# A change to a kernel

A Trainium2 kernel in raw Bass. Each change is traced through the code before it is run; then its result is given, and at the end why.

## The inputs

From the reference program:

~~~python
kernel_name = 'mk_conv_attn_hybrid_d4_conv_nchw512_r2_e3ce12'
~~~

The reference program's inputs, by name, type and shape:

~~~text
x: float32 [4, 256, 32, 32]
L0_conv_g_w: float32 [1, 256]
L0_conv_g_b: float32 [1]
L0_conv_theta_w: float32 [1, 256]
L0_conv_theta_b: float32 [1]
L0_conv_phi_w: float32 [1, 256]
L0_conv_phi_b: float32 [1]
L0_conv_w_w: float32 [256, 1]
L0_conv_w_b: float32 [256]
L0_conv_bn_gamma: float32 [256]
L0_conv_bn_beta: float32 [256]
L0_conv_bn_mean: float32 [256]
L0_conv_bn_var: float32 [256]
L0_conv_fc1_w: float32 [32, 256]
L0_conv_fc2_w: float32 [256, 32]
L1_conv_Wq: float32 [256, 256]
L1_conv_Wkv: float32 [512, 256]
L1_conv_Wo: float32 [256, 256]
L1_conv_bo: float32 [256]
L2_attn_ip_w: float32 [256, 256]
L2_attn_ip_b: float32 [256]
L2_attn_fw_ln_g: float32 [2, 256]
L2_attn_fw_ln_b: float32 [2, 256]
L2_attn_fw_slow_w: float32 [2, 776, 256]
L2_attn_fw_out_w: float32 [2, 256, 256]
L2_attn_ff_ln_g: float32 [256]
L2_attn_ff_ln_b: float32 [256]
L2_attn_ff_w1: float32 [1024, 256]
L2_attn_ff_b1: float32 [1024]
L2_attn_ff_w2: float32 [256, 1024]
L2_attn_ff_b2: float32 [256]
L2_ffn_input_patterns: float32 [1024, 256]
L2_ffn_process_input_weights: float32 [512, 1024]
L2_ffn_process_values: float32 [512, 128]
L2_ffn_output_input_weights: float32 [1024, 128]
L2_ffn_output_patterns: float32 [1024, 256]
L3_attn_w_qkv: float32 [256, 768]
L3_attn_conv_w: float32 [8, 8]
L3_attn_conv_b: float32 [8]
L3_attn_bn_gamma: float32 [8]
L3_attn_bn_beta: float32 [8]
L3_attn_w_out: float32 [256, 256]
L3_attn_b_out: float32 [256]
L3_ffn_w1: float32 [8, 256, 512]
L3_ffn_b1: float32 [8, 512]
L3_ffn_w2: float32 [8, 512, 256]
L3_ffn_b2: float32 [8, 256]
L3_ffn_wg: float32 [256, 8]
L3_ffn_bg: float32 [8]
~~~

## The kernel

This version passes the check below. Parts that the changes do not touch are left out, as marked.

~~~python
from contextlib import ExitStack
import concourse.bass as bass
from concourse import mybir
ALU = mybir.AluOpType
ACT = mybir.ActivationFunctionType
AX = mybir.AxisListType
F32 = mybir.dt.float32
P = 128
B, C, HW = 4, 256, 1024
T = B * HW
CH = C // P
GROUP = 512
NG = T // GROUP
TILE = 128
NT = T // TILE
HEADS, DH = 8, 32
# ... lines 17 to 22 left out
class Steps:
    def __init__(self, eng, sem):
        self.eng, self.sem, self.n = eng, sem, 0
    def clear(self):
        self.eng.sem_clear(self.sem)
        self.n = 0
    def mark(self, ins):
        ins.then_inc(self.sem, 1)
        self.n += 1
    def sync(self):
        self.eng.wait_ge(self.sem, self.n)
    def done(self, ins):
        ins.then_inc(self.sem, 1)
        self.n += 1
        self.eng.wait_ge(self.sem, self.n)
# ... lines 38 to 45 left out
        self.X = self.sb("X", [P, CH, T])
# ... lines 47 to 50 left out
        self.psum = ctx.enter_context(nc.psum_tensor("psum", [P, 8, 512], F32))
        self.bank = [self.psum[:, i, :] for i in range(8)]
    def sb(self, name, shape, ctx=None):
        return (ctx or self.ctx).enter_context(self.nc.sbuf_tensor(name, shape, F32))
# ... lines 55 to 58 left out
    def credit(eng, sem, n):
        eng.sem_inc(sem, n)
# ... lines 61 to 64 left out
    def const(self, name, lo=0, hi=P):
        return self.K[lo:hi, CONST[name], :]
# ... lines 67 to 86 left out
    nc, d, X = k.nc, k.d, k.X
# ... lines 88 to 90 left out
        sb = lambda n, s: k.sb(n, s, ctx)
# ... lines 92 to 107 left out
        st = sb("c_st", [P, CH, 2, 6])
# ... lines 109 to 119 left out
        s_w, s_map, s_th, s_pool, s_fc1, s_hid, s_fc2, s_exp, s_gst, s_gavg, s_gvar, s_gsd, s_pg, s_img = (
            k.sem("s_c_" + n) for n in "w map th pool fc1 hid fc2 exp gst gavg gvar gsd pg img".split())
        s_var, s_std, s_vps, s_vm, s_ops, s_om, s_dch = (
            k.sem("s_c_" + n) for n in "var std vps vm ops om dch".split())
        bank = k.bank
# ... lines 125 to 273 left out
def norm_stage(k, name, src, dst, gain=None, shift=None):
# ... lines 275 to 277 left out
        sq = k.sb(f"{name}_sq", [P, 2, CH, GROUP], ctx)
        var = k.sb(f"{name}_var", [P, 2, GROUP], ctx)
        rstd = k.sb(f"{name}_rstd", [P, 2, GROUP], ctx)
        s_mean, s_cen, s_sq, s_msq, s_var, s_std, s_dch = (
            k.sem(f"s_{name}_{n}") for n in "mean cen sq msq var std dch".split())
        bank = k.bank
# ... lines 284 to 345 left out
def dense_stage(k, name, w_dram, src, dst, bias=None, add=False):
# ... lines 347 to 349 left out
        s_w, s_mm, s_out = (k.sem(f"s_{name}_{n}") for n in "w mm out".split())
        bank = k.bank
# ... lines 352 to 384 left out
def ffn_stage(k, H, Y):
# ... lines 386 to 388 left out
    with ExitStack() as ctx:
# ... lines 390 to 393 left out
        s_w, s_up, s_relu, s_down, s_out = (k.sem(f"s_ff_{n}") for n in "w up relu down out".split())
        bank = k.bank
        with nc.Block() as block:
# ... lines 397 to 422 left out
            def _(act):
                act.wait_ge(s_w, 48)
                with act.Fori(0, NG // 2) as i:
                    for u in range(2):
                        for f in range(FT):
                            act.wait_ge(s_up, i * 2 * FT + u * FT + f + 1)
                            act.activation(hid[:, u, f, :], bank[f % 4][:, :], ACT.Relu,
                                           bias=b1[:, f:f + 1]).then_inc(s_relu, 1)
# ... lines 431 to 442 left out
def fast_weight_stage(k, layer, H):
# ... lines 444 to 446 left out
    QKN = 2 * C
    with ExitStack() as ctx:
        sb = lambda n, s: k.sb(f"{n_}_{n}", s, ctx)
# ... lines 450 to 465 left out
        keep = sb("keep", [P, NT])
# ... lines 467 to 472 left out
        bank = k.bank
# ... lines 474 to 477 left out
        rows = lambda c: slice(32 * c, 32 * c + 32)
        with nc.Block() as block:
# ... lines 480 to 488 left out
            def _(pe):
                def project(i):
                    pe.wait_ge(s_staged, i + 1)
                    for b, (lo, hi) in ((0, (0, QKN)), (3, (QKN, 3 * C + HEADS))):
                        for h in range(CH):
                            mm = pe.matmul(bank[b][:, 0:hi - lo], stage[:, h, :], w[:, h, lo:hi],
                                           start=(h == 0), stop=(h == CH - 1))
                    mm.then_inc(s_proj, 1)
                def turn(i, u):
                    pe.wait_ge(s_qk, i + 1)
                    for c in range(4):
                        pe.transpose(bank[2][:, P * c:P * c + P], qk[:, u, P * c:P * c + P], k.const("ident"))
                    for c in range(2):
                        mm = pe.transpose(bank[5][:, P * c:P * c + P], rhs[:, 1, P * c:P * c + P],
                                          k.const("ident"))
                    mm.then_inc(s_tr, 1)
# ... lines 505 to 528 left out
                def propagate(i, it):
                    for g in range(2):
# ... lines 531 to 535 left out
                        src = (rk if it else r0)[g]
# ... lines 537 to 638 left out
            def _(act):
                def exponentials(i):
                    act.wait_ge(s_dif, i + 1)
                    act.activation(ex[:, :], dif[:, :], ACT.Exp)
                    act.activation(eb[:, 0, :], bank[3][:, C:C + HEADS], ACT.Exp, scale=-1.0).then_inc(s_exp, 1)
                def turned(i, u):
                    act.wait_ge(s_tr, i + 1)
                    def split(per_head, src):
                        for j in range(HG):
                            last = act.activation(per_head[rows(j), :, j, :],
                                                  src[rows(j), :].rearrange("p (g t) -> p g t", g=2), ACT.Copy)
                        last.then_inc(s_trc, 1)
                    kt, bt, qt = bank[2][:, C:QKN], bank[5][:, 0:C], bank[2][:, 0:C]
# ... lines 652 to 683 left out
            def _(dve):
# ... lines 685 to 704 left out
                def masked(i, g):
                    dve.wait_ge(s_gram, i * 2 + g + 1)
                    L, Lt = (grid(bk(g)[:, :]) for bk in (BL, BT))
                    own.mark(dve.tensor_tensor(l8t[g][:, :, :], Lt, over("m8t"), ALU.mult))
                    own.mark(dve.tensor_tensor(l8[g][:, :, :], L, over("m8"), ALU.mult))
                    own.done(dve.tensor_tensor(loff[g][:, :, :], L, over("moff"), ALU.mult))
                    dve.tensor_tensor(z1[g][:, :, :], over("ident"), l8t[g][:, :, :],
                                      ALU.subtract).then_inc(s_l8, 1)
# ... lines 713 to 840 left out
def pattern_stage(k, H, unsure):
    nc, d = k.nc, k.d
    FAR = 2.0 ** 100
    N_IN, N_PROC, N_OUT, D_PV = 1024, 512, 1024, 128
    IN, PROC, OUT = (N_IN, 128, 4, 0), (N_PROC, 64, 4, 1), (N_OUT, 128, 5, 2)
    with ExitStack() as ctx:
        sb = lambda n, s: k.sb(f"pt_{n}", s, ctx)
# ... lines 848 to 869 left out
        bank, psum = k.bank, k.psum
        flat = lambda ap: ap.rearrange("p b n -> p (b n)")
        NR = NT // 4
        X, Y = 0, 2
# ... lines 874 to 877 left out
        with nc.Block() as block:
# ... lines 879 to 920 left out
            def _(pe):
# ... lines 922 to 929 left out
                def turn(v, u, job):
                    pe.wait_ge(s_k, job + 1)
                    pe.wait_ge(s_tc, job + 1)
                    for c in range(N_IN // P):
                        mm = pe.transpose(bank[2 + c // 4][:, P * (c % 4):P * (c % 4) + P],
                                          kept[:, v + u, P * c:P * c + P], k.const("ident"))
                    mm.then_inc(s_t, 1)
                    pe.wait_ge(s_tc, job + 2)
# ... lines 938 to 992 left out
            def _(act):
                def gelu(v, u, n, src, ready, at, sig):
                    act.wait_ge(ready, at)
                    act.activation(acts[:, v + u, 0:n], src, ACT.Gelu,
                                   accum_out=total[:, v + u:v + u + 1]).then_inc(sig, 1)
# ... lines 998 to 1006 left out
                def after_process(i, v, last):
                    for u in range(2):
                        act.wait_ge(s_top, 4 * i + v + u + 1)
                        act.activation(ex[:, u, :], acts[:, v + u, 0:N_PROC], ACT.Exp,
                                       bias=top[:, u:u + 1]).then_inc(s_ex, 1)
# ... lines 1012 to 1046 left out
            def _(dve):
# ... lines 1048 to 1052 left out
                def kth_largest(v, layer):
                    n, keep, counts, row = layer
# ... lines 1055 to 1095 left out
                    both(lambda u: dve.scalar_tensor_tensor(pick[:, u, :], num[:, 0, :], near[:, u, 0:1],
                                                            best[:, u, :], ALU.is_equal, ALU.mult,
                                                            accum_out=kth[:, u, 1:2]))
# ... lines 1099 to 1101 left out
                    both(lambda u: dve.scalar_tensor_tensor(eq7[:, u, :], num[:, 1, 0:7], near[:, u, 1:2],
                                                            eq7[:, u, :], ALU.is_equal, ALU.mult,
                                                            accum_out=sg[:, u, 4:5]))
# ... lines 1105 to 1114 left out
                def process(i, v):
                    for u in range(2):
                        dve.wait_ge(s_gp, 4 * i + v + u + 2)
                        dve.tensor_reduce(top[:, u:u + 1], acts[:, v + u, 0:N_PROC], AX.X, ALU.max,
                                          negate=True).then_inc(s_top, 1)
# ... lines 1120 to 1124 left out
                    both(lambda u: dve.scalar_tensor_tensor(side[:, u, 0:N_PROC], over[:, u, 0:N_PROC], 1.0,
                                                            ex[:, u, :], ALU.mult, ALU.mult,
                                                            accum_out=tot[:, u, 0:1]))
# ... lines 1128 to 1132 left out
                def round_(i, last=False):
# ... lines 1134 to 1144 left out
                    dve.wait_ge(s_k, 8 * i + (10 if not last else 8))
# ... lines 1146 to 1151 left out
                dve.wait_ge(s_k, 2)
# ... lines 1153 to 1159 left out
def unsure_stage(k, unsure, flag):
    nc = k.nc
    s_sum, s_flag = k.sem("s_us_sum"), k.sem("s_us_flag")
    with nc.Block() as block:
        @block.tensor
        def _(pe):
# ... lines 1166 to 1168 left out
            mm.then_inc(s_sum, 1)
        @block.vector
        def _(dve):
            dve.wait_ge(s_sum, 1)
# ... lines 1173 to 1175 left out
def search_stage(k, H):
    nc, d = k.nc, k.d
    TAKEN = -(2.0 ** 100)
    N_IN, N_PROC, N_OUT, D_PV = 1024, 512, 1024, 128
    K_IN, K_PROC, K_OUT = 128, 64, 128
    with ExitStack() as ctx:
        sb = lambda n, s: k.sb(f"ps_{n}", s, ctx)
# ... lines 1183 to 1191 left out
        ex = sb("ex", [P, N_PROC]); tot = sb("tot", [P, 2])
        agg = sb("agg", [P, TILE])
        (s_w, s_staged, s_a, s_g, s_k, s_t, s_tc, s_p, s_gp, s_top, s_ex, s_kp, s_tp, s_tpc, s_ag, s_agc,
         s_o, s_go, s_ko, s_to, s_toc, s_y, s_x, s_dch) = (k.sem(f"s_ps_{n}") for n in (
             "w staged a g k t tc p gp top ex kp tp tpc ag agc o go ko to toc y x dch").split())
        bank, psum = k.bank, k.psum
        with nc.Block() as block:
            @block.sync
            def _(sp):
                for to, n in ((w_in, "pt_in"), (w_proc, "pt_proc"), (w_val, "pt_val"), (w_out, "pt_out")):
                    sp.dma_start(to[:, :, :], d[n]).then_inc(s_w, 16)
                sp.dma_start(w_oi[:, :], d["pt_oi"]).then_inc(s_w, 16)
            @block.gpsimd
            def _(pool):
                with pool.Fori(0, NT) as i:
                    pool.wait_ge(s_a, i + 1)
                    pool.tensor_copy(stage[:, :, :], H[:, :, bass.ds(i * TILE, TILE)]).then_inc(s_staged, 1)
            @block.tensor
            def _(pe):
                pe.wait_ge(s_w, 80)
                k.credit(pe, s_a, 1)
                with pe.Fori(0, NT) as i:
# ... lines 1214 to 1219 left out
                    mm.then_inc(s_a, 1)
                    pe.wait_ge(s_k, i + 1)
# ... lines 1222 to 1224 left out
                    mm.then_inc(s_t, 1)
# ... lines 1226 to 1255 left out
            def _(act):
                flat = lambda ap: ap.rearrange("p b n -> p (b n)")
                k.credit(act, s_go, 1)
                with act.Fori(0, NT) as i:
                    act.wait_ge(s_a, i + 2)
                    act.activation(acts[:, :], flat(psum[:, 0:2, :]), ACT.Gelu).then_inc(s_g, 1)
                    act.wait_ge(s_t, i + 1)
                    act.activation(flat(keptT[:, :, :]), flat(psum[:, 2:4, :]), ACT.Copy).then_inc(s_tc, 1)
# ... lines 1264 to 1266 left out
                    act.activation(ex[:, :], acts[:, 0:N_PROC], ACT.Exp, bias=top[:, 0:1]).then_inc(s_ex, 1)
                    act.wait_ge(s_tp, i + 1)
                    act.activation(flat(keptT[:, 0:4, :]), bank[5], ACT.Copy).then_inc(s_tpc, 1)
                    act.wait_ge(s_ag, i + 1)
                    act.activation(agg[:, :], bank[6][:, 0:TILE], ACT.Copy).then_inc(s_agc, 1)
                    act.wait_ge(s_o, i + 1)
                    act.activation(acts[:, :], flat(psum[:, 0:2, :]), ACT.Gelu).then_inc(s_go, 1)
                    act.wait_ge(s_to, i + 1)
                    act.activation(flat(keptT[:, :, :]), flat(psum[:, 2:4, :]), ACT.Copy).then_inc(s_toc, 1)
            @block.vector
            def _(dve):
                own = Steps(dve, s_dch)
                def take(n, count, first=None):
                    own.done(dve.memset(best[:, :], 0.0))
                    for r in range(count // 8):
                        src = (left if r else acts)[:, 0:n]
# ... lines 1283 to 1286 left out
                with dve.Fori(0, NT) as i:
# ... lines 1288 to 1290 left out
                    dve.scalar_tensor_tensor(kept[:, :], left[:, :], TAKEN, acts[:, :], ALU.is_equal,
                                             ALU.mult).then_inc(s_k, 1)
# ... lines 1293 to 1295 left out
                    dve.wait_ge(s_ex, i + 1)
# ... lines 1297 to 1299 left out
                    dve.tensor_scalar(kept[:, 0:N_PROC], kept[:, 0:N_PROC], tot[:, 1:2], None,
                                      ALU.mult).then_inc(s_kp, 1)
                    dve.wait_ge(s_go, i + 2)
                    take(N_OUT, K_OUT)
                    dve.scalar_tensor_tensor(kept[:, :], left[:, :], TAKEN, acts[:, :], ALU.is_equal,
                                             ALU.mult).then_inc(s_ko, 1)
                    dve.wait_ge(s_y, i + 1)
                    dve.tensor_copy(H[:, :, bass.ds(i * TILE, TILE)],
                                    bank[7][:, 0:CH * TILE].rearrange("p (h t) -> p h t", h=CH)).then_inc(s_x, 1)
                dve.wait_ge(s_x, NT)
@stage
def head_mixing_stage(k, H):
    nc, d = k.nc, k.d
    QT_, QB = 16, 128
# ... lines 1314 to 1351 stand in the diff
                sp.dma_start(qmask[:, :, :], d["hm_qmask"]).then_inc(s_w, 16)
                sp.dma_start(cbcol[:, :], d["hm_cbcol"]).then_inc(s_w, 16)
# ... lines 1354 to 1439 stand in the diff
                                    g = 4 * o + j
# ... lines 1441 to 1559 stand in the diff
                cb = k.V[:, VEC["conv_b"], :]
                own.done(dve.tensor_scalar(st[:, 6, :], bank[1][:, 0:CH], 1.0 / (float(B) * HW * HW), None, ALU.mult))
                own.done(dve.tensor_tensor(st[:, 6, :], st[:, 6, :], cb, ALU.subtract))
                own.done(dve.scalar_tensor_tensor(st[:, 2, :], st[:, 1, :], -2.0, st[:, 6, :], ALU.mult, ALU.add))
                own.done(dve.tensor_tensor(st[:, 2, :], st[:, 2, :], st[:, 6, :], ALU.mult))
                own.done(dve.tensor_tensor(st[:, 2, :], st[:, 2, :], st[:, 0, :], ALU.add))
                dve.tensor_scalar(st[:, 3, :], st[:, 2, :], EPS, None, ALU.add).then_inc(s_var, 1)
                dve.wait_ge(s_sd, 1)
                own.done(dve.reciprocal(st[:, 5, :], st[:, 4, :]))
                own.done(dve.tensor_tensor(st[:, 5, :], st[:, 5, :], k.V[:, VEC["bn3_gamma"], :], ALU.mult))
                own.done(dve.scalar_tensor_tensor(st[:, 6, :], st[:, 6, :], -1.0, st[:, 5, :], ALU.mult, ALU.mult))
                own.done(dve.tensor_tensor(st[:, 6, :], st[:, 6, :], k.V[:, VEC["bn3_beta"], :], ALU.add))
                for h in range(CH):
                    own.done(dve.tensor_scalar(toff[:, h, :], vsum[:, :, h], st[:, 6, h:h + 1], None, ALU.mult))
# ... lines 1574 to 1579 left out
def expert_stage(k, H):
    nc, d, X = k.nc, k.d, k.X
    E, F = 8, 512
    FT = F // P
    with ExitStack() as ctx:
        sb = lambda n, s: k.sb(f"ex_{n}", s, ctx)
# ... lines 1586 to 1588 left out
        one = sb("one", [E, E, P])
# ... lines 1590 to 1595 left out
        (s_w, s_staged, s_lg, s_lgc, s_sub, s_exp, s_gate, s_gt, s_gtc, s_bc, s_up, s_relu, s_hid, s_down, s_out,
         s_dch) = (k.sem(f"s_ex_{n}") for n in names)
        bank = k.bank
        with nc.Block() as block:
            @block.sync
            def _(sp):
                for to, n in ((wg[:, :, :], "ex_wg"), (bg[:, :], "ex_bg"), (one[:, :, :], "ex_one"),
                              (b2[:, :], "ex_b2"), (b1[:, :, :], "ex_b1"), (w1[:, :, :, :], "ex_w1"),
                              (w2[:, :, :, :], "ex_w2")):
                    sp.dma_start(to, d[n]).then_inc(s_w, 16)
            @block.gpsimd
            def _(pool):
                with pool.Fori(0, NT) as i:
                    pool.wait_ge(s_lg, i + 1)
                    pool.tensor_copy(stage[:, :, :], H[:, :, bass.ds(i * TILE, TILE)]).then_inc(s_staged, 1)
# ... lines 1611 to 1661 left out
            def _(act):
# ... lines 1663 to 1665 left out
                act.activation(ge[:, :, :], cmp_[:, :, :], ACT.Exp).then_inc(s_exp, 1)
                for c in range(NT // 4):
                    act.wait_ge(s_gt, c + 1)
                    act.activation(gT[:, GROUP * c:GROUP * c + GROUP], bank[c % 4][0:E, :], ACT.Copy).then_inc(s_gtc, 1)
                with act.Fori(0, NG) as g:
                    for e in range(E):
                        for f in range(FT):
# ... lines 1673 to 1675 left out
                            act.activation(r[:, e % 2, f, :], bank[f], ACT.Relu,
                                           bias=b1[:, e, f:f + 1]).then_inc(s_relu, 1)
# ... lines 1678 to 1724 left out
def pattern_layer(k, H):
    with ExitStack() as ctx:
        unsure = k.sb("unsure", [P, 2], ctx)
        flag = ctx.enter_context(k.nc.sbuf_tensor("flag", [1, 1], mybir.dt.int32))
# ... lines 1729 to 1731 left out
        rows = k.nc.values_load(flag[:, :], min_val=0, max_val=2 ** 20)
# ... lines 1733 to 1738 left out
def store_stage(k, out, src=None):
    nc = k.nc
    s = k.sem("s_stored")
    src = k.X if src is None else src
    with nc.Block() as block:
        @block.sync
        def _(sp):
            for h in range(CH):
                sp.dma_start(out[:, P * h:P * h + P, :].rearrange("b p n -> p b n"),
                             src[:, h, :].rearrange("p (b n) -> p b n", b=B)).then_inc(s, 16)
            sp.wait_ge(s, 16 * CH)
def program(nc, d, out):
    with ExitStack() as ctx:
# ... lines 1752 to 1754 left out
        H = k.sb("H", [P, CH, T])
# ... lines 1756 to 1779 left out
    return np.ascontiguousarray(np.stack([m[n].astype(np.float32) for n in CONST], 1))
def layout(inputs):
# ... lines 1782 to 1784 left out
    rows = lambda w: w.reshape(w.shape[0] // P, P, w.shape[1]).transpose(1, 0, 2)
# ... lines 1786 to 1812 left out
        out[f"slow{n}"] = rows(np.concatenate(cols, 0).T)
        out[f"fo{n}"] = rows(a["L2_attn_fw_out_w"][n].T)
    out["ff_w1"] = rows(a["L2_attn_ff_w1"].T)
    out["ff_w2"] = rows(a["L2_attn_ff_w2"].T)
    start = np.zeros((3, 2, 6), np.float32)
    for row, (n, slope) in enumerate(((1024, 2.884), (512, 2.884), (1024, 3.3))):
        width = 400 / (0.3989 * 0.206 * n)
        start[row, 0] = np.array([slope, 0, slope - width, 0, slope + width, 0]) / n
        start[row, 1] = [0, 0, 0, 400, 0, -400]
    out["pt_start"] = np.repeat(start[None], P, 0)
    num = np.stack([np.arange(8), np.arange(1, 9), np.array([1, -1, 0, 0, 0, 0, 0, 0])])
    out["pt_num"] = np.repeat(num[None].astype(np.float32), P, 0)
    out["pt_in"] = rows(a["L2_ffn_input_patterns"].T)
    out["pt_proc"] = rows(a["L2_ffn_process_input_weights"].T)
# ... lines 1827 to 1836 stand in the diff
    out["hm_out"] = rows(a["L3_attn_w_out"])
    out["ex_w1"] = a["L3_ffn_w1"].reshape(8, CH, P, 512).transpose(2, 0, 1, 3)
    out["ex_w2"] = a["L3_ffn_w2"].reshape(8, 4, P, C).transpose(2, 0, 1, 3)
    out["ex_b1"] = a["L3_ffn_b1"].reshape(8, 4, P).transpose(2, 0, 1)
    out["ex_b2"] = a["L3_ffn_b2"]
    out["ex_wg"] = rows(a["L3_ffn_wg"])
    out["ex_bg"] = np.repeat(a["L3_ffn_bg"][None], P, 0)
    out["ex_one"] = np.repeat(np.eye(8, dtype=np.float32)[:, :, None], P, 2)
    out["ff_b1"] = a["L2_attn_ff_b1"].reshape(-1, P).T
    return {n: np.ascontiguousarray(w) for n, w in out.items()}
def kernel(**inputs):
    import concourse.bacc as bacc
    from concourse.bass_utils import run_bass_kernel_spmd
# ... lines 1850 to 1858 left out
~~~

## The check

Each version is built for the chip and then run in the instruction-level simulator with its race detector on. The run must end, and the outputs must be finite and agree with the reference within bounds. A version can fail by a data race, a semaphore race, a deadlock, NaN or inf, wrong values, a read of memory that it has not written, or a refusal by the build. The simulator fills memory that was never written with NaN and refuses most reads of bytes that still belong to an earlier tile.

## Change 1, to the kernel above

~~~diff
--- before.py
+++ after.py
@@ -1314,38 +1314,44 @@
     NQ = QB // QT_
     NB = HW // QB
     MT = HW // P
+    NPAIR = HEADS // 2
+    TI = NB * NQ
     SCALE = float(DH) ** -0.5
     with ExitStack() as ctx:
         sb = lambda n, s: k.sb(f"hm_{n}", s, ctx)
-        w = sb("w", [P, CH, 3 * C])
+        w = sb("w", [P, CH, 2 * C])
+        wq = sb("wq", [P, CH, NPAIR, P])
         wcol = sb("wcol", [P, HEADS])
         wrow = sb("wrow", [P, CH, HEADS])
-        qmask = sb("qmask", [P, 4, QT_])
+        qmask = sb("qmask", [P, 2, QT_])
         kron = sb("kron", [P, HEADS, QT_])
         hb = sb("hb", [P, CH, HW])
-        q = sb("q", [P, CH, HW]); kt = sb("kt", [P, CH, HW]); v = sb("v", [P, MT, C])
-        qd = sb("qd", [P, 2, CH, 4, QT_])
+        q = sb("q", [P, NPAIR, HW]); kt = sb("kt", [P, NPAIR, 512]); v = sb("v", [P, MT, C])
+        qd = sb("qd", [P, 2, NPAIR, 2, QT_])
         ex = sb("ex", [P, 2, HW])
         nm = sb("nm", [P, 2]); rsum = sb("rsum", [P, 2]); rinv = sb("rinv", [P, 2])
         mix = sb("mix", [P, 2, HEADS * QT_])
+        Aq = sb("Aq", [P, 2, HW])
         A = sb("A", [P, MT, HEADS, QB])
         junk = sb("junk", [P, HW])
-        ssq = sb("ssq", [P, NQ]); ssum = sb("ssum", [P, NQ])
+        ssq = sb("ssq", [P, B * TI]); ssum = sb("ssum", [P, 1])
         cbcol = sb("cbcol", [P, 1])
         lane = sb("lane", [P, CH, P])
         sums = sb("sums", [P, 1])
         plus = sb("plus", [P, HW])
         vsum = sb("vsum", [P, B, CH])
         st = sb("st", [P, 8, CH]); toff = sb("toff", [P, CH, B])
-        names = "w kron hb proj qkv vproj vc vs vsc qd s nm ex mix a ac pv pvc ssq ssqd tot var sd dch pch ach img aq sum".split()
-        (s_w, s_kron, s_hb, s_proj, s_qkv, s_vproj, s_vc, s_vs, s_vsc, s_qd, s_s, s_nm, s_ex, s_mix, s_a, s_ac,
-         s_pv, s_pvc, s_ssq, s_ssqd, s_tot, s_var, s_sd, s_dch, s_pch, s_ach, s_img, s_aq, s_sum) = (
+        names = ("w kron hb q q_act q_dve k k_ev v v_ev vs vs_ev qd s nm ex rinv mix aq cp sq run t ac pv pv_ev "
+                 "tot var sd dch pch").split()
+        (s_w, s_kron, s_hb, s_q, s_q_act, s_q_dve, s_k, s_k_ev, s_v, s_v_ev, s_vs, s_vs_ev, s_qd, s_s, s_nm, s_ex, s_rinv,
+         s_mix, s_aq, s_cp, s_sq, s_run, s_t, s_ac, s_pv, s_pv_ev, s_tot, s_var, s_sd, s_dch, s_pch) = (
              k.sem(f"s_hm_{n}") for n in names)
         bank, psum = k.bank, k.psum
         flat2 = lambda ap: ap.rearrange("p b n -> p (b n)")
         with nc.Block() as block:
             @block.sync
             def _(sp):
+                sp.dma_start(wq[:, :, :, :], d["hm_wq"]).then_inc(s_w, 16)
                 sp.dma_start(w[:, :, :], d["hm_w"]).then_inc(s_w, 16)
                 sp.dma_start(wcol[:, :], d["hm_wcol"]).then_inc(s_w, 16)
                 sp.dma_start(wrow[:, :, :], d["hm_wrow"]).then_inc(s_w, 16)
@@ -1354,86 +1360,104 @@
                 sp.dma_start(lane[:, :, :], d["hm_lane"]).then_inc(s_w, 16)
             @block.gpsimd
             def _(pool):
-                pool.wait_ge(s_w, 96)
+                def masked(b, i, u):
+                    pool.wait_ge(s_s, b * TI + i + 1)
+                    src = q[:, :, bass.ds(i * QT_, QT_)].unsqueeze(2).broadcast_to([P, NPAIR, 2, QT_])
+                    pool.tensor_tensor(qd[:, u, :, :, :], src,
+                                       qmask[:, :, :].unsqueeze(1).broadcast_to([P, NPAIR, 2, QT_]),
+                                       ALU.mult).then_inc(s_qd, 1)
+                def weights(b, i, u):
+                    pool.wait_ge(s_rinv, b * TI + i + 1)
+                    pool.tensor_tensor(mix[:, u, :], kron[:, :, :].rearrange("p g n -> p (g n)"),
+                                       rinv[:, u:u + 1].broadcast_to([P, HEADS * QT_]), ALU.mult).then_inc(s_mix, 1)
+                pool.wait_ge(s_w, 112)
+                pool.wait_ge(s_kron, 1)
+                k.credit(pool, s_s, 2)
                 with pool.Fori(0, B) as b:
-                    pool.wait_ge(s_vproj, b * 2 + 1)
+                    pool.wait_ge(s_v, b + 1)
                     pool.tensor_copy(hb[:, :, :], H[:, :, bass.ds(b * HW, HW)]).then_inc(s_hb, 1)
-                    with pool.Fori(0, NB) as n:
-                        pool.wait_ge(s_qkv, b * 4 + 4)
-                        for t in range(NQ):
-                            i = (b * NB + n) * NQ + t
-                            pool.wait_ge(s_s, i + 1)
-                            for h in range(CH):
-                                src = q[:, h, bass.ds(n * QB + t * QT_, QT_)].unsqueeze(1).broadcast_to([P, 4, QT_])
-                                last = pool.tensor_tensor(qd[:, t % 2, h, :, :], src, qmask[:, :, :], ALU.mult)
-                                if h == 0:
-                                    last.then_inc(s_pch, 1)
-                            last.then_inc(s_qd, 1)
+                    pool.wait_ge(s_q_act, b * 4 + 4)
+                    pool.wait_ge(s_q_dve, b * 4 + 4)
+                    masked(b, 0, 0)
+                    masked(b, 1, 1)
+                    with pool.Fori(0, TI // 2 - 1) as j:
+                        for u in range(2):
+                            masked(b, j * 2 + u + 2, u)
+                            weights(b, j * 2 + u, u)
+                    for u in range(2):
+                        weights(b, TI - 2 + u, u)
             @block.tensor
             def _(pe):
-                pe.wait_ge(s_w, 96)
-                k.credit(pe, s_vproj, 1)
-                k.credit(pe, s_s, 2)
+                pe.wait_ge(s_w, 112)
+                k.credit(pe, s_v, 1)
+                k.credit(pe, s_pv_ev, 2)
+                k.credit(pe, s_cp, 1)
                 with pe.Fori(0, B) as b:
-                    pe.wait_ge(s_hb, b + 1)
-                    pe.wait_ge(s_pvc, b * NB * 2 + 1)
-                    for m in range(2):
-                        for o in range(CH):
+                    def project():
+                        pe.wait_ge(s_hb, b + 1)
+                        pe.wait_ge(s_pv_ev, b * NB * 2 + 2)
+                        for pr in range(NPAIR):
                             for n in range(2):
                                 for h in range(CH):
-                                    mm = pe.matmul(bank[4 * m + 2 * o + n], w[:, h, C * m + P * o:C * m + P * o + P],
+                                    mm = pe.matmul(bank[2 * pr + n], wq[:, h, pr, :], hb[:, h, 512 * n:512 * n + 512],
+                                                   start=(h == 0), stop=(h == CH - 1))
+                                mm.then_inc(s_q, 1)
+                        for pr in range(NPAIR):
+                            if pr % 2 == 0:
+                                pe.wait_ge(s_q_dve, b * 4 + pr // 2 + 1)
+                            else:
+                                pe.wait_ge(s_q_act, b * 4 + pr // 2 + 1)
+                            for n in range(2):
+                                for h in range(CH):
+                                    mm = pe.matmul(bank[pr][64 * n:64 * n + 64, :], w[:, h, 64 * pr:64 * pr + 64],
                                                    hb[:, h, 512 * n:512 * n + 512], start=(h == 0), stop=(h == CH - 1))
-                                mm.then_inc(s_proj, 1)
-                    for m in range(MT):
-                        if m == 0:
-                            pe.wait_ge(s_qkv, b * 4 + 4)
-                        if m == 4:
-                            pe.wait_ge(s_ach, b * 4 + 4)
+                            mm.then_inc(s_k, 1)
+                        pe.wait_ge(s_q_act, b * 4 + 4)
+                        pe.wait_ge(s_q_dve, b * 4 + 4)
+                        for m in range(MT):
+                            if m == MT - 1:
+                                pe.wait_ge(s_k_ev, b * 4 + 4)
+                                pe.wait_ge(s_qd, b * TI + 2)
+                            for h in range(CH):
+                                mm = pe.matmul(bank[4 + m // 2][:, C * (m % 2):C * (m % 2) + C],
+                                               hb[:, h, P * m:P * m + P], w[:, h, C:2 * C],
+                                               start=(h == 0), stop=(h == CH - 1))
+                        mm.then_inc(s_v, 1)
+                    def value_sums():
+                        pe.wait_ge(s_v_ev, b * 2 + 2)
                         for h in range(CH):
-                            mm = pe.matmul(bank[m][:, 0:C], hb[:, h, P * m:P * m + P],
-                                           w[:, h, 2 * C:3 * C], start=(h == 0), stop=(h == CH - 1))
-                        if m % 4 == 3:
-                            mm.then_inc(s_vproj, 1)
-                    pe.wait_ge(s_vc, b * 2 + 2)
-                    for h in range(CH):
-                        for m in range(MT):
-                            mm = pe.matmul(bank[6][:, h:h + 1], v[:, m, P * h:P * h + P], k.const("one")[:, 0:1],
-                                           start=(m == 0), stop=(m == MT - 1))
-                    mm.then_inc(s_vs, 1)
-                    pe.wait_ge(s_vsc, b + 1)
-                    def scores(blk, t):
-                        pe.wait_ge(s_qd, blk * NQ + t + 1)
+                            for m in range(MT):
+                                mm = pe.matmul(bank[4][:, h:h + 1], v[:, m, P * h:P * h + P], k.const("one")[:, 0:1],
+                                               start=(m == 0), stop=(m == MT - 1))
+                        mm.then_inc(s_vs, 1)
+                        pe.wait_ge(s_vs_ev, b + 1)
+                    def scores(i, u):
+                        for pr in range(NPAIR):
+                            for c in range(2):
+                                mm = pe.matmul(bank[2 * u + c][32 * pr:32 * pr + 32, :],
+                                               qd[64 * c:64 * c + 64, u, pr, :, :].rearrange("p j n -> p (j n)"),
+                                               kt[64 * c:64 * c + 64, pr, :], start=True, stop=True)
+                        mm.then_inc(s_s, 1)
+                    def mixed(i, u, more):
+                        if more:
+                            pe.wait_ge(s_qd, b * TI + i + 3)
+                            pe.wait_ge(s_ex, b * TI + i + 1)
+                        pe.wait_ge(s_mix, b * TI + i + 1)
+                        pe.wait_ge(s_cp, b * TI + i + 1)
                         for c in range(2):
-                            for a in range(CH):
-                                mm = pe.matmul(bank[2 * (t % 2) + c][64 * a:64 * a + 64, :],
-                                               qd[:, t % 2, a, :, :].rearrange("p j n -> p (j n)"),
-                                               kt[:, a, 512 * c:512 * c + 512], start=True, stop=True)
-                        mm.then_inc(s_s, 1)
-                    def mixed(blk, t):
-                        pe.wait_ge(s_mix, blk * NQ + t + 1)
-                        if t:
-                            pe.wait_ge(s_ac, blk * NQ + t)
-                        for m in range(MT):
-                            mm = pe.matmul(bank[4 + m // 4][:, P * (m % 4):P * (m % 4) + P],
-                                           ex[:, t % 2, P * m:P * m + P], mix[:, t % 2, :], start=True, stop=True)
-                        mm.then_inc(s_a, 1)
-                        pe.wait_ge(s_sum, blk * NQ + t + 1)
-                        pe.wait_ge(s_ssq, blk * NQ + t + 1)
-                        if t == 0:
-                            pe.wait_ge(s_pvc, blk * 2 + 1)
-                        for c in range(2):
-                            mm = pe.matmul(bank[6 + c], mix[:, t % 2, :], ex[:, t % 2, 512 * c:512 * c + 512],
+                            mm = pe.matmul(bank[4 + c], mix[:, u, :], ex[:, u, 512 * c:512 * c + 512],
                                            start=True, stop=True)
                         mm.then_inc(s_aq, 1)
-                    def block_of_queries(n, last):
-                        blk = b * NB + n
-                        for t in range(NQ):
-                            mixed(blk, t)
-                            if not (last and t >= NQ - 2):
-                                scores(blk, t + 2)
-                        pe.wait_ge(s_ac, blk * NQ + NQ)
-                        pe.wait_ge(s_sum, blk * NQ + NQ + 1)
-                        pe.wait_ge(s_ssq, blk * NQ + NQ + 1)
+                    def turn(i, u, free=True):
+                        pe.wait_ge(s_cp, b * TI + i + 2)
+                        if free:
+                            pe.wait_ge(s_ac, b * TI + i)
+                        for m in range(MT):
+                            mm = pe.transpose(bank[6 + m // 4][:, P * (m % 4):P * (m % 4) + P],
+                                              Aq[:, u, P * m:P * m + P], k.const("ident"))
+                        mm.then_inc(s_t, 1)
+                    def values(n):
+                        pe.wait_ge(s_ac, b * TI + n * NQ + NQ)
                         for m in range(MT):
                             for o in range(CH):
                                 for j in range(4):
@@ -1441,119 +1465,156 @@
                                     mm = pe.matmul(bank[6 + o][32 * j:32 * j + 32, 0:QB], v[:, m, DH * g:DH * g + DH],
                                                    A[:, m, g, :], start=(m == 0), stop=(m == MT - 1))
                         mm.then_inc(s_pv, 1)
-                    scores(b * NB, 0)
-                    scores(b * NB, 1)
-                    with pe.Fori(0, NB - 1) as n:
-                        block_of_queries(n, False)
-                    block_of_queries(NB - 1, True)
-                pe.wait_ge(s_ssqd, B * NB + 1)
-                pe.wait_ge(s_pvc, B * NB * 2 + 1)
+                    def block_of_queries(n, first, last):
+                        for t in range(NQ):
+                            i = n * NQ + t
+                            more = not (last and t >= NQ - 2)
+                            mixed(i, t % 2, more)
+                            if t == 0 and not first:
+                                turn(i - 1, 1)
+                            if t == 1 and not first:
+                                values(n - 1)
+                            if t > 1:
+                                turn(i - 1, (t - 1) % 2)
+                            if more:
+                                scores(i + 2, t % 2)
+                            if t == 1:
+                                if not first:
+                                    pe.wait_ge(s_pv_ev, b * NB * 2 + n * 2 + 2)
+                                turn(i - 1, 0, free=not first)
+                    project()
+                    scores(0, 0)
+                    scores(1, 1)
+                    value_sums()
+                    block_of_queries(0, True, False)
+                    with pe.Fori(1, NB - 1) as n:
+                        block_of_queries(n, False, False)
+                    block_of_queries(NB - 1, False, True)
+                    turn(TI - 1, 1)
+                    values(NB - 1)
+                pe.wait_ge(s_run, B * TI + 1)
+                pe.wait_ge(s_dch, 1)
                 for h in range(CH):
-                    pe.matmul(bank[0][:, NQ * h:NQ * h + NQ], lane[:, h, :], ssum[:, :], start=True, stop=True)
+                    pe.matmul(bank[0][:, h:h + 1], lane[:, h, :], ssum[:, :], start=True, stop=True)
                     mm = pe.matmul(bank[1][:, h:h + 1], lane[:, h, :], sums[:, :], start=True, stop=True)
                 mm.then_inc(s_tot, 1)
             @block.scalar
             def _(act):
                 k.load_table(act, ACT.Exp)
-                k.credit(act, s_ssq, 1)
                 with act.Fori(0, B) as b:
-                    for j in range(2):
-                        for n in range(2):
-                            act.wait_ge(s_proj, b * 8 + 4 + 2 * j + n + 1)
-                            act.activation(kt[:, j, 512 * n:512 * n + 512], bank[4 + 2 * j + n],
-                                           ACT.Copy).then_inc(s_ach, 1)
-                    act.wait_ge(s_ach, b * 4 + 4)
-                    def exponentials(blk, t):
-                        act.wait_ge(s_nm, blk * NQ + t + 1)
-                        act.activation(ex[:, t % 2, :], flat2(psum[:, 2 * (t % 2):2 * (t % 2) + 2, :]), ACT.Exp,
-                                       bias=nm[:, t % 2:t % 2 + 1],
-                                       accum_out=rsum[:, t % 2:t % 2 + 1]).then_inc(s_ex, 1)
-                    def block_of_queries(n, last):
-                        blk = b * NB + n
-                        for t in range(NQ):
-                            if not (last and t == NQ - 1):
-                                exponentials(blk, t + 1)
-                            if t == 0:
-                                act.wait_ge(s_ssqd, blk + 1)
-                            act.wait_ge(s_sum, blk * NQ + t + 2)
-                            act.activation(junk[:, :], flat2(psum[:, 6:8, :]), ACT.Square,
-                                           accum_out=ssq[:, t:t + 1]).then_inc(s_ssq, 1)
-                            act.wait_ge(s_ssq, blk * NQ + t + 2)
-                    exponentials(b * NB, 0)
-                    with act.Fori(0, NB - 1) as n:
-                        block_of_queries(n, False)
-                    block_of_queries(NB - 1, True)
+                    def exponentials(i, u):
+                        act.wait_ge(s_nm, b * TI + i + 1)
+                        act.activation(ex[:, u, :], flat2(psum[:, 2 * u:2 * u + 2, :]), ACT.Exp,
+                                       bias=nm[:, u:u + 1], accum_out=rsum[:, u:u + 1]).then_inc(s_ex, 1)
+                    def squares(i, u):
+                        act.wait_ge(s_cp, b * TI + i + 2)
+                        act.activation(junk[:, :], Aq[:, u, :], ACT.Square,
+                                       accum_out=ssq[:, bass.ds(b * TI + i, 1)]).then_inc(s_sq, 1)
+                    def keep(i, u, fresh=False):
+                        act.wait_ge(s_aq, b * TI + i + 1)
+                        if not fresh:
+                            act.wait_ge(s_t, b * TI + i - 1)
+                            act.wait_ge(s_run, b * TI + i)
+                            act.wait_ge(s_sq, b * TI + i - 1)
+                        act.activation(Aq[:, u, :], flat2(psum[:, 4:6, :]), ACT.Copy).then_inc(s_cp, 1)
+                    for pr in range(NPAIR):
+                        act.wait_ge(s_q, b * 8 + 2 * pr + 2)
+                        act.activation(q[:, pr, 512:HW], bank[2 * pr + 1], ACT.Copy, scale=SCALE).then_inc(s_q_act, 1)
+                    for pr in range(NPAIR):
+                        act.wait_ge(s_k, b * 4 + pr + 1)
+                        act.activation(kt[:, pr, :], bank[pr], ACT.Copy).then_inc(s_k_ev, 1)
+                    exponentials(0, 0)
+                    exponentials(1, 1)
+                    keep(0, 0, fresh=True)
+                    squares(0, 0)
+                    act.wait_ge(s_aq, b * TI + 1)
+                    exponentials(2, 0)
+                    keep(1, 1, fresh=True)
+                    with act.Fori(1, TI // 2 - 1) as j:
+                        for u in range(2):
+                            i = j * 2 + u
+                            squares(i - 1, 1 - u)
+                            act.wait_ge(s_aq, b * TI + i)
+                            exponentials(i + 1, 1 - u)
+                            keep(i, u)
+                    squares(TI - 3, 1)
+                    act.wait_ge(s_aq, b * TI + TI - 2)
+                    exponentials(TI - 1, 1)
+                    keep(TI - 2, 0)
+                    squares(TI - 2, 0)
+                    keep(TI - 1, 1)
+                    squares(TI - 1, 1)
                 act.wait_ge(s_var, 1)
                 act.activation(st[:, 4, :], st[:, 3, :], ACT.Sqrt).then_inc(s_sd, 1)
             @block.vector
             def _(dve):
-                own = Steps(dve, s_dch)
-                k.credit(dve, s_pvc, 1)
-                k.credit(dve, s_ssqd, 1)
-                dve.wait_ge(s_w, 96)
+                own = Steps(dve, s_pch)
+                dve.wait_ge(s_w, 112)
                 dve.tensor_tensor(kron[:, :, :], k.const("mkron").rearrange("p (g n) -> p g n", g=HEADS),
                                   wcol[:, :].unsqueeze(2).broadcast_to([P, HEADS, QT_]), ALU.mult).then_inc(s_kron, 1)
-                dve.wait_ge(s_kron, 1)
-                own.done(dve.memset(ssum[:, :], 0.0))
-                dve.memset(sums[:, :], 0.0).then_inc(s_sum, 1)
+                dve.memset(sums[:, :], 0.0).then_inc(s_run, 1)
+                dve.wait_ge(s_run, 1)
                 with dve.Fori(0, B) as b:
-                    own.clear()
-                    for o in range(CH):
-                        for n in range(2):
-                            dve.wait_ge(s_proj, b * 8 + 2 * o + n + 1)
-                            dve.tensor_scalar(q[:, o, 512 * n:512 * n + 512], bank[2 * o + n], SCALE, None,
-                                              ALU.mult).then_inc(s_qkv, 1)
+                    def maxima(i, u):
+                        dve.wait_ge(s_s, b * TI + i + 3)
+                        dve.tensor_reduce(nm[:, u:u + 1], flat2(psum[:, 2 * u:2 * u + 2, :]),
+                                          AX.X, ALU.max, negate=True).then_inc(s_nm, 1)
+                    def inverse(i, u):
+                        dve.wait_ge(s_ex, b * TI + i + 1)
+                        dve.reciprocal(rinv[:, u:u + 1], rsum[:, u:u + 1]).then_inc(s_rinv, 1)
+                    def running(i, u):
+                        dve.wait_ge(s_cp, b * TI + i + 2)
+                        dve.wait_ge(s_run, b * TI + i + 1)
+                        dve.tensor_scalar(plus[:, :], Aq[:, u, :], cbcol[:, :], sums[:, :],
+                                          ALU.add, ALU.add, accum_out=sums[:, :]).then_inc(s_run, 1)
+                    def evacuate(i, t):
+                        dve.wait_ge(s_t, b * TI + i + 1)
+                        dve.tensor_copy(A[:, :, :, QT_ * t:QT_ * t + QT_],
+                                        flat2(psum[:, 6:8, :]).rearrange("p (m g n) -> p m g n", m=MT, g=HEADS)
+                                        ).then_inc(s_ac, 1)
+                    def outputs(n):
+                        dve.wait_ge(s_pv, b * NB + n + 1)
+                        for o in range(CH):
+                            dve.tensor_copy(H[:, o, bass.ds(b * HW + n * QB, QB)],
+                                            bank[6 + o][:, 0:QB]).then_inc(s_pv_ev, 1)
+                    def block_of_queries(n, first, last):
+                        for t in range(NQ):
+                            i = n * NQ + t
+                            more = not (last and t == NQ - 1)
+                            if more:
+                                maxima(i + 1, (t + 1) % 2)
+                            if not (first and t == 0):
+                                running(i - 1, (t - 1) % 2)
+                            if more:
+                                inverse(i + 1, (t + 1) % 2)
+                            if t == 1 and not first:
+                                outputs(n - 1)
+                            if not (first and t == 0):
+                                evacuate(i - 1, (t - 1) % NQ)
+                    for pr in range(NPAIR):
+                        dve.wait_ge(s_q, b * 8 + 2 * pr + 1)
+                        dve.tensor_scalar(q[:, pr, 0:512], bank[2 * pr], SCALE, None, ALU.mult).then_inc(s_q_dve, 1)
+                    dve.wait_ge(s_v, b + 2)
                     for m in range(2):
-                        dve.wait_ge(s_vproj, b * 2 + m + 2)
-                        dve.tensor_copy(v[:, 4 * m:4 * m + 4, :], psum[:, 4 * m:4 * m + 4, 0:C]).then_inc(s_vc, 1)
+                        dve.tensor_copy(v[:, 4 * m:4 * m + 4, :],
+                                        psum[:, 4 + 2 * m:6 + 2 * m, :].rearrange("p b (m c) -> p (b m) c", c=C)
+                                        ).then_inc(s_v_ev, 1)
+                    maxima(0, 0)
                     dve.wait_ge(s_vs, b + 1)
                     dve.tensor_copy(vsum[:, bass.ds(b, 1), :].rearrange("p b h -> p (b h)"),
-                                    bank[6][:, 0:CH]).then_inc(s_vsc, 1)
-                    def maxima(blk, t):
-                        dve.wait_ge(s_s, blk * NQ + t + 3)
-                        dve.tensor_reduce(nm[:, t % 2:t % 2 + 1], flat2(psum[:, 2 * (t % 2):2 * (t % 2) + 2, :]),
-                                          AX.X, ALU.max, negate=True).then_inc(s_nm, 1)
-                    def weights(blk, t):
-                        dve.wait_ge(s_ex, blk * NQ + t + 1)
-                        own.done(dve.reciprocal(rinv[:, t % 2:t % 2 + 1], rsum[:, t % 2:t % 2 + 1]))
-                        dve.tensor_scalar(mix[:, t % 2, :], kron[:, :, :].rearrange("p g n -> p (g n)"),
-                                          rinv[:, t % 2:t % 2 + 1], None, ALU.mult).then_inc(s_mix, 1)
-                    def block_of_queries(n, last):
-                        blk = b * NB + n
-                        own.clear()
-                        def evacuate(t):
-                            dve.wait_ge(s_a, blk * NQ + t + 1)
-                            dve.tensor_copy(A[:, :, :, QT_ * t:QT_ * t + QT_],
-                                            flat2(psum[:, 4:6, :]).rearrange("p (m g n) -> p m g n", m=MT, g=HEADS)
-                                            ).then_inc(s_ac, 1)
-                        def running(t):
-                            dve.wait_ge(s_aq, blk * NQ + t + 1)
-                            dve.wait_ge(s_sum, blk * NQ + t + 1)
-                            dve.tensor_scalar(plus[:, :], flat2(psum[:, 6:8, :]), cbcol[:, :], sums[:, :],
-                                              ALU.add, ALU.add, accum_out=sums[:, :]).then_inc(s_sum, 1)
-                        for t in range(NQ):
-                            if not (last and t == NQ - 1):
-                                maxima(blk, t + 1)
-                            evacuate(t)
-                            if not (last and t == NQ - 1):
-                                weights(blk, t + 1)
-                            running(t)
-                        dve.wait_ge(s_pv, blk + 1)
-                        for o in range(CH):
-                            dve.tensor_copy(H[:, o, bass.ds(b * HW + n * QB, QB)],
-                                            bank[6 + o][:, 0:QB]).then_inc(s_pvc, 1)
-                        dve.wait_ge(s_ssq, blk * NQ + NQ + 1)
-                        dve.tensor_tensor(ssum[:, :], ssum[:, :], ssq[:, :], ALU.add).then_inc(s_ssqd, 1)
-                        dve.wait_ge(s_ssqd, blk + 2)
-                    maxima(b * NB, 0)
-                    weights(b * NB, 0)
-                    with dve.Fori(0, NB - 1) as n:
-                        block_of_queries(n, False)
-                    block_of_queries(NB - 1, True)
-                own.clear()
+                                    bank[4][:, 0:CH]).then_inc(s_vs_ev, 1)
+                    inverse(0, 0)
+                    block_of_queries(0, True, False)
+                    with dve.Fori(1, NB - 1) as n:
+                        block_of_queries(n, False, False)
+                    block_of_queries(NB - 1, False, True)
+                    running(TI - 1, 1)
+                    evacuate(TI - 1, NQ - 1)
+                    outputs(NB - 1)
+                dve.wait_ge(s_sq, B * TI)
+                dve.tensor_reduce(ssum[:, :], ssq[:, :], AX.X, ALU.add).then_inc(s_dch, 1)
                 dve.wait_ge(s_tot, 1)
-                own.done(dve.tensor_reduce(st[:, 0, :], bank[0][:, 0:CH * NQ].rearrange("p (h n) -> p h n", h=CH),
-                                           AX.X, ALU.add))
+                own.done(dve.tensor_copy(st[:, 0, :], bank[0][:, 0:CH]))
                 own.done(dve.tensor_reduce(st[:, 1, :], wrow[:, :, :], AX.X, ALU.add))
                 own.done(dve.tensor_scalar(st[:, 0, :], st[:, 0, :], 1.0 / (float(B) * HW * HW), None, ALU.mult))
                 own.done(dve.tensor_scalar(st[:, 1, :], st[:, 1, :], 1.0 / HW, None, ALU.mult))
@@ -1827,10 +1888,11 @@
     out["pt_val"] = rows(a["L2_ffn_process_values"])
     out["pt_oi"] = a["L2_ffn_output_input_weights"].T
     out["pt_out"] = rows(a["L2_ffn_output_patterns"])
-    out["hm_w"] = rows(a["L3_attn_w_qkv"])
+    out["hm_w"] = rows(a["L3_attn_w_qkv"][:, C:])
+    out["hm_wq"] = np.repeat(rows(a["L3_attn_w_qkv"][:, :C]).reshape(P, CH, 4, 1, 64), 2, 3).reshape(P, CH, 4, P)
     out["hm_wcol"] = np.repeat(a["L3_attn_conv_w"].T, P // HEADS, 0)
     out["hm_wrow"] = np.repeat(a["L3_attn_conv_w"], DH, 0).reshape(CH, P, HEADS).transpose(1, 0, 2)
-    out["hm_qmask"] = np.repeat((np.arange(P)[:, None, None] // DH == np.arange(4)[None, :, None]), 16, 2).astype(np.float32)
+    out["hm_qmask"] = np.repeat((np.arange(P)[:, None, None] % 64 // DH == np.arange(2)[None, :, None]), 16, 2).astype(np.float32)
     out["hm_cbcol"] = np.repeat(a["L3_attn_conv_b"], P // HEADS)[:, None]
     mine = np.arange(P)[:, None, None] // 16 == np.arange(CH)[None, :, None] * 4 + np.arange(P)[None, None, :] // DH
     out["hm_lane"] = mine.astype(np.float32)
~~~

### Trace

1. The diff, in order.
 - Buffers: `w` becomes [P,2,512], with new `wq` [P,2,4,128]. `q` becomes [P,4,1024], `kt` [P,4,512], `qd` [P,2,4,2,16]. `Aq` [P,2,1024] is new, `ssq` becomes [P,256], `ssum` [P,1]. 31 semaphore names are listed.
 - sync: one DMA more.
 - Pool: masks q and now forms `mix`.
 - PE: projections, value sums, scores, `mixed`, `turn` and `values` are reordered.
 - ACT: new q and K evacuations, `exponentials`, `keep`, `squares`.
 - DVE: `maxima`, `inverse`, `running`, `evacuate`, `outputs`, and the final reduce.
 - layout: `hm_w`, `hm_wq`, `hm_qmask`.

2. Names, DMAs, space. The names string gives 26 words up to `pv_ev`, then 5, so 31; the tuple has 17 + 14 = 31. DMAs are wq, w, wcol, wrow, qmask, cbcol, lane: 7 x 16 = 112, matching all three waits. Growth is 2 KiB (w and wq), 8 KiB (q), 8 KiB (Aq) and about 1 KiB of `ssq`. X, H and this stage's buffers make roughly 172 KiB, far enough below about 208 KiB. The lines that build `d` are left out.

3. Layout. `hm_wq` goes (P,2,256) to (P,2,4,1,64), is repeated to (P,2,4,2,64), then (P,2,4,128). Pair pr therefore has its 64 q rows on both partition halves. `hm_w` holds K in columns 0:256 and V in 256:512, as the slices read it. The K matmul puts keys 512n.. on partitions 64n. `scores` contracts 64 partitions at 64c and writes bank 2u+c, rows 32pr+16j+n, which is head 2pr+j. The mask `% 64 // DH` picks j. Keys 512c land in bank 2u+c, so the order is kept.

4. Do two row tiles meet in one bank? c=0 writes bank 2u, c=1 bank 2u+1, and pr only changes the column tile. The Trainium skill's PSUM page forbids different row tiles in one bank; here they stay apart. Starts 0/64 in rows and 0/32/64/96 in columns are legal.

5. Projection banks. q uses banks 2pr+n. K writes bank pr: bank 0 after `s_q_dve` 4b+1, bank 1 after `s_q_act` 4b+1, banks 2 and 3 after 4b+2. Each is exactly the evacuation of that bank. V fills banks 4 to 7 after both reach 4b+4. In one V bank the m-even group ends before the m-odd start clears the bits. K groups occupy quadrants 0-1 and 2-3. DVE reads V after `s_v` b+2 (credit 1), and `(b m)` merges at stride 256.

6. First scores. The m=7 trip waits `s_k_ev` 4b+4 and `s_qd` 64b+2. Pool's `masked` 0 and 1 wait `s_s` 64b+1 and 64b+2, met by the credit 2 plus 64 per earlier batch. Both q counts are awaited before reading q. No circle: q evacuation needs only q matmuls. `value_sums` writes bank 4 after `s_v_ev` 2b+2 and waits `s_vs_ev` before `mixed` uses it.

7. Counts per batch: `masked` 2+62 = 64, `weights` 62+2 = 64, scores 2+62 = 64. ACT exponentials are 0, 1, 2, the loop's 3..62, then 63. Keeps are 0, 1, 2..61, 62, 63. Squares are 0, 1..60, 61, 62, 63. Running, evacuate and turn each give 64. All bases b*TI agree.

8. Can `keep(i)` overwrite `Aq[u]` still in use? It waits `s_t` i-1 (turn i-2), `s_run` i (initial 1, running i-2) and `s_sq` i-1 (squares i-2). With `fresh=True` in batch 1, PE turned 63 before its new projection. DVE ran `running(63)` before `maxima(0)`, whose count ACT has waited on. `squares(63)` waited `keep(63)`, behind `squares(62)`; `squares(0)` waits `keep(0)` before `keep(1)` takes slot 1. Every reader is accounted for.

9. The removed `s_ssq` wait after each square: does `junk` meet an open write? `squares(i)` waits `s_cp` i+2, its own engine's `keep(i)`, issued after `squares(i-1)`; ScalarE is strict FIFO by the Trainium skill's TensorE page. The earlier square is behind that completion.

10. Banks 4 and 5, `ex`, `mix`. `mixed(i)` waits `s_cp` i+1, which with PE's credit means `keep(i-1)`. `exponentials(i+1)` waits `s_aq` i, so `mixed(i-1)` has read that `ex`. `weights(i)` follows `masked(i+2)`, waiting on `scores(i)`, issued after `mixed(i-2)`. For tail i=62, rinv 63 needs exp 62, which waited aq 61, so `mixed(60)` is done. Tail i=63 needs aq 62. `rinv`, `rsum` and `nm` follow the same chain.

11. Banks 0 to 3: `scores(i+2)` comes after `s_ex` i+1, hence after maxima and exp of i. Pool's q for the next batch: PE saw qd 64 at i=61 and Pool issues the hb copy after it.

12. Banks 6 and 7 around a block edge, n=1. PE: mixed 8, turn 7 (ac 7), scores 10, mixed 9, values(0) waiting ac 8, scores 11, `s_pv_ev` 16b+4, turn 8. DVE: at i=8 maxima 9, running 7, inverse 9, evacuate 7; at i=9 maxima 10, running 8, inverse 10, outputs(0), evacuate 8. Two outputs plus credit 2 give 4. A slot 0 is rewritten only after `s_pv`. Last block: turn 63 waits cp 65 and ac 63, values(7) waits ac 64.

13. Is there a circle at i=9? mixed 9 needs mix 9, from inverse 9, exp 9, aq 8 (mixed 7): earlier. It needs qd 12, from scores 9: earlier. cp 10 needs keep 8, which needs turn 6, running 6: earlier. inverse 10 needs exp 10, which needs mixed 8 and scores 10, both ahead of values(0). outputs(0) then meets values(0). No circle remains.

14. Next batch projection: `s_pv_ev` 16(b)+2 covers banks 6, 7; cp 65 covered 4, 5; mix 64 covered 0-3. kt is rewritten after PE's last scores, v after `s_pv`.

15. End. `s_sq` 256 precedes the reduce of 256 written columns. PE waits `s_run` 257 = 1+256 and `s_dch` 1. st[:,0] is now the bank 0 pair of columns. `own` starts at 0 on `s_pch`. Pool's new operands are SBUF with at most three free dims. Lines 1574 to 1579 are left out and could name a removed semaphore; nothing printed does.

16. Each access traced has an ordering line. The riskiest new one is the rewriting of `Aq` by `keep`, closed by its waits on `s_t`, `s_run`, `s_sq` and, for fresh ones, by the batch hand-over. The forecast is that the version will pass.

Verdict before the run: it passes the check (chance of passing: 85 in 100).

### Result

The version passed the check. It also gave the right result on a Trainium2 chip.

## Why change 1 passed

A near version failed with a semaphore race:

~~~text
SemaphoreRace: PE (I-9508) waits for semaphore $104 s_hm_q_ev >= 1, which can be met by DVE (I-10702) (incremented it to 1) and also by DVE (I-10702) (incremented it to 1), DVE (I-10706) (incremented it to 3): on hardware the wait may pass after either.
~~~

From that version to this one:

~~~diff
--- before.py
+++ after.py
@@ -1342,7 +1342,7 @@
         vsum = sb("vsum", [P, B, CH])
         st = sb("st", [P, 8, CH]); toff = sb("toff", [P, CH, B])
-        names = ("w kron hb q q_ev k k_ev v v_ev vs vs_ev qd s nm ex rinv mix aq cp sq run t ac pv pv_ev "
+        names = ("w kron hb q q_act q_dve k k_ev v v_ev vs vs_ev qd s nm ex rinv mix aq cp sq run t ac pv pv_ev "
                  "tot var sd dch pch").split()
-        (s_w, s_kron, s_hb, s_q, s_q_ev, s_k, s_k_ev, s_v, s_v_ev, s_vs, s_vs_ev, s_qd, s_s, s_nm, s_ex, s_rinv,
+        (s_w, s_kron, s_hb, s_q, s_q_act, s_q_dve, s_k, s_k_ev, s_v, s_v_ev, s_vs, s_vs_ev, s_qd, s_s, s_nm, s_ex, s_rinv,
          s_mix, s_aq, s_cp, s_sq, s_run, s_t, s_ac, s_pv, s_pv_ev, s_tot, s_var, s_sd, s_dch, s_pch) = (
              k.sem(f"s_hm_{n}") for n in names)
@@ -1377,5 +1377,6 @@
                     pool.wait_ge(s_v, b + 1)
                     pool.tensor_copy(hb[:, :, :], H[:, :, bass.ds(b * HW, HW)]).then_inc(s_hb, 1)
-                    pool.wait_ge(s_q_ev, b * 8 + 8)
+                    pool.wait_ge(s_q_act, b * 4 + 4)
+                    pool.wait_ge(s_q_dve, b * 4 + 4)
                     masked(b, 0, 0)
                     masked(b, 1, 1)
@@ -1403,5 +1404,8 @@
                                 mm.then_inc(s_q, 1)
                         for pr in range(NPAIR):
-                            pe.wait_ge(s_q_ev, b * 8 + pr + 1)
+                            if pr % 2 == 0:
+                                pe.wait_ge(s_q_dve, b * 4 + pr // 2 + 1)
+                            else:
+                                pe.wait_ge(s_q_act, b * 4 + pr // 2 + 1)
                             for n in range(2):
                                 for h in range(CH):
@@ -1409,5 +1413,6 @@
                                                    hb[:, h, 512 * n:512 * n + 512], start=(h == 0), stop=(h == CH - 1))
                             mm.then_inc(s_k, 1)
-                        pe.wait_ge(s_q_ev, b * 8 + 8)
+                        pe.wait_ge(s_q_act, b * 4 + 4)
+                        pe.wait_ge(s_q_dve, b * 4 + 4)
                         for m in range(MT):
                             if m == MT - 1:
@@ -1515,5 +1520,5 @@
                     for pr in range(NPAIR):
                         act.wait_ge(s_q, b * 8 + 2 * pr + 2)
-                        act.activation(q[:, pr, 512:HW], bank[2 * pr + 1], ACT.Copy, scale=SCALE).then_inc(s_q_ev, 1)
+                        act.activation(q[:, pr, 512:HW], bank[2 * pr + 1], ACT.Copy, scale=SCALE).then_inc(s_q_act, 1)
                     for pr in range(NPAIR):
                         act.wait_ge(s_k, b * 4 + pr + 1)
@@ -1589,5 +1594,5 @@
                     for pr in range(NPAIR):
                         dve.wait_ge(s_q, b * 8 + 2 * pr + 1)
-                        dve.tensor_scalar(q[:, pr, 0:512], bank[2 * pr], SCALE, None, ALU.mult).then_inc(s_q_ev, 1)
+                        dve.tensor_scalar(q[:, pr, 0:512], bank[2 * pr], SCALE, None, ALU.mult).then_inc(s_q_dve, 1)
                     dve.wait_ge(s_v, b + 2)
                     for m in range(2):
~~~

The easiest place to break is the hand-over of banks 0 to 3 from the q projection to the K projection. ACT empties `bank[2 * pr + 1]` and DVE empties `bank[2 * pr]`, with nothing ordering the two engines against each other, while PE reuses `bank[pr]` one at a time.

The passing code gives each engine its own count. For even `pr`, `pe.wait_ge(s_q_dve, b * 4 + pr // 2 + 1)` means DVE has emptied bank 0 or 2. For odd `pr`, the same count on `s_q_act` means ACT has emptied bank 1 or 3. Each semaphore has one incrementing engine, so a value names its evacuations.

The near version had both engines increment `s_q_ev`, and PE waited for `b * 8 + pr + 1`. The message reports `s_hm_q_ev >= 1` met after I-10702 alone, or after I-10702 and I-10706 with the count at 3. The missing increment is likely ACT's. The rule drawn from the message, for increments of 1 as here, is that an increment which a wait does not count must be ordered after the wait or after the increments that it counted. By the code, ACT's first copy could satisfy `>= 1` while bank 0 was still unread, so PE could overwrite it; that harm was not run on a chip. The full waits for 8 needed all eight increments of a batch and became two waits for 4. The passing version's chip result was right.

The trace in hindsight. The forecast was right. Step 5 decided it: it matches each K bank to the count of the engine that empties it (bank 0 to `s_q_dve` 4b+1, bank 1 to `s_q_act` 4b+1, banks 2 and 3 to 4b+2). It does not remark that each count has a single incrementing engine, the property the near version lacked, though its matching relies on it. Recounted: 31 names, 112 on `s_w`, 64 steps per batch, 257 on `s_run`.

Step 15 left open whether lines 1574 to 1579 name a removed semaphore; the build and run settle that nothing there stops the kernel. The space estimate in step 2 is settled too, since the build accepted it.

To carry over. When a change splits the evacuation of PSUM banks between two engines and a third reuses the banks one by one, check that each partial wait counts increments of only the engine that empties that bank; a shared count of increments of 1, as here, is safe only where every increment that it does not count is ordered after the wait or after the increments that it counted.
